# A change to a kernel

A Trainium2 kernel in raw Bass. Each change is traced through the code before it is run; then its result is given, and at the end why.

## The inputs

From the reference program:

~~~python
kernel_name = 'mk_adj_preln_d1_adj_r2_001c57'
_drawn_inputs = setup_inputs
def setup_inputs(seed: int=0):
    np.random.seed(seed)
    _w = jnp.asarray
    def _rec_inputs():
        import jax
        import jax.numpy as jnp
        _gk = jax.random.key(seed)
        x = 7.22e-05 + 1 * jax.random.normal(jax.random.fold_in(_gk, 1), (32, 256, 1024), jnp.float32)
        _a = jax.random.bernoulli(jax.random.fold_in(_gk, 2), 0.03125, (256, 256))
        _a = jnp.logical_or(_a, jnp.swapaxes(_a, -1, -2))
        _a = jnp.logical_or(_a, jnp.eye(256, dtype=bool))
        _af = _a.astype(jnp.float32)
        _af = _af * jax.random.uniform(jax.random.fold_in(_gk, 3), (256, 256), jnp.float32, 0.05, 0.0885215)
        adj = _af
        return (x, adj)
    x, adj = _rec_inputs()
    def _L0_gnn_setup():
        import jax, jax.numpy as jnp
        import numpy as np
        B, S, N = (8, 256, 1024)
        HID = 256
        K = 8
        def _construct_adj(x, k):
            Bn, Sn, Nn = x.shape
            fv = x.mean(axis=1)
            nf = fv / jnp.linalg.norm(fv, axis=1, keepdims=True)
            sim = nf[:, :, None] * nf[:, None, :]
            kk = min(k, Nn - 1)
            _, idx = jax.lax.top_k(sim, kk + 1)
            idx = idx[..., 1:]
            b_ix = jnp.arange(Bn)[:, None, None]
            r_ix = jnp.arange(Nn)[None, :, None]
            adj = jnp.zeros((Bn, Nn, Nn), x.dtype).at[b_ix, r_ix, idx].set(1.0)
            adj = jnp.maximum(adj, jnp.swapaxes(adj, 1, 2))
            d = jnp.arange(Nn)
            adj = adj.at[:, d, d].set(1.0)
            return adj
        def _gc(x, adj, W, b):
            deg = adj.sum(axis=2, keepdims=True)
            deg = jnp.where(deg == 0, jnp.ones_like(deg), deg)
            h = x @ W.T + b
            return jnp.einsum('bij,bjh->bih', adj / deg, h)
        key = jax.random.key(seed)
        k0, k1, k2 = jax.random.split(key, 3)
        x = jax.random.normal(k0, (B, S, N), jnp.float32)
        W1 = jax.random.normal(k1, (HID, S), jnp.float32) * 0.02
        b1 = jnp.zeros((HID,), jnp.float32)
        W2 = jax.random.normal(k2, (S, HID), jnp.float32) * 0.02
        b2 = jnp.zeros((S,), jnp.float32)
        return {'x': x, 'W1': W1, 'b1': b1, 'W2': W2, 'b2': b2}
    _L0_gnn_all = _L0_gnn_setup()
    _L0_gnn_in = {k: v for k, v in _L0_gnn_all.items() if k in ('b1', 'b2')}
    del _L0_gnn_all
    return {'x': x, 'adj': adj, 'L0_gnn_b1': _L0_gnn_in['b1'], 'L0_gnn_b2': _L0_gnn_in['b2']}
def setup_inputs(seed=0):
    import zlib
    import numpy as np
    out = dict(_drawn_inputs(seed))
    spreads = {'L0_gnn_b1': (0.0, 0.341), 'L0_gnn_b2': (0.0, 0.1)}
    factors = {}
    for name, (base, spread) in spreads.items():
        noise = np.random.default_rng([zlib.crc32(name.encode()), seed]).standard_normal(out[name].shape)
        drawn = base * np.exp(spread * noise) if base else spread * noise
        out[name] = jnp.asarray(drawn.astype(out[name].dtype))
    for name, factor in factors.items():
        out[name] = (out[name] * factor).astype(out[name].dtype)
    return out
~~~

## The kernel

This version passes the check below. Parts that the changes do not touch are left out, as marked.

~~~python
from contextlib import ExitStack
import numpy as np
import concourse.bass as bass
from concourse import mybir
F32 = mybir.dt.float32
F32R = mybir.dt.float32r
BF16 = mybir.dt.bfloat16
U32 = mybir.dt.uint32
ALU = mybir.AluOpType
ACT = mybir.ActivationFunctionType
AX_X = mybir.AxisListType.X
P = 128
KF = 2
S = KF * P
N = 1024
H = 512
G = 4
NX = 4
NR = 4
NH = 7
LEAD = 7
RB = 8
K_TOP = 8
NCLS = 8
NSRC = 9
T_MARK = -1e-30
M_MARK = -4.0
PAST = -5.0
BIG = -(2.0 ** 120)
C_COMMON, C_STATIC = 4, 6
# ... lines 31 to 35 left out
    own = 1.0 - np.diag(adj)
    return adj, own
COLS = {}
def constants(n_groups):
    adj, own = class_tables()
# ... lines 41 to 43 left out
    base = np.zeros((P, n_groups))
    for k in range(n_groups):
        base[:, k] = (k * G + quad) * N + np.where((row >= 8) & (row < 16), row - 7, 0)
    parts = [
# ... lines 48 to 50 left out
        ("adj", np.tile(adj.reshape(1, -1), (P, 1))),
        ("keep_own", np.tile(keep_own.reshape(1, -1), (P, 1))),
        ("own", np.tile(own[None], (P, 1))),
        ("adj_common", np.tile(adj[None, :, C_COMMON] * D0, (P, 1))),
        ("adj_static", np.tile(adj[None, :, C_STATIC], (P, 1))),
# ... lines 56 to 62 left out
    at = 0
# ... lines 64 to 73 left out
def build(nc, x, x_t, w_t, b1, b2, small, staged, out):
    NB = x.shape[0]
    LAST = NB - 1
    GROUPS = NB // G
    S_WID = small.shape[1]
    with ExitStack() as ctx:
        def sb(name, shape, dt=F32):
            return ctx.enter_context(nc.sbuf_tensor(name, shape, dt))
        def pb(name, shape, dt=F32):
            return ctx.enter_context(nc.psum_tensor(name, shape, dt))
        def sem(name):
            return ctx.enter_context(nc.semaphore(name))
        xin = sb("xin", [P, NX, KF, N])
        res = sb("res", [P, NR, KF, N])
        hb = sb("hb", [P, NH, KF, N])
# ... lines 89 to 105 left out
        mv = sb("mv", [P, KF, 2])
        std = sb("std", [P, KF])
        rstd = sb("rstd", [P, KF, RB])
        nmean = sb("nmean", [P, KF, RB])
        h_tot = sb("h_tot", [P, KF, RB])
        best = sb("best", [P, 8])
        first = sb("first", [P, 8])
        found = sb("found", [P, 8], U32)
        picked = sb("picked", [P, 8])
        node = sb("node", [P, 1])
        rows = sb("rows", [P, 1], U32)
        xg = sb("xg", [P, S])
        hg = sb("hg", [P, KF, G, 16])
        h_sel = sb("h_sel", [P, KF, G, 2])
        cnt = sb("cnt", [P, 1])
        cnt_d = sb("cnt_d", [P, G * NCLS])
        cnt_b = sb("cnt_b", [P, G, NCLS])
        mix = sb("mix", [P, 2, G, NCLS, NSRC])
        deg = sb("deg", [P, G, NCLS])
        rdeg = sb("rdeg", [P, 2, G, NCLS])
        rdeg2 = sb("rdeg2", [P, 2, G])
        src1 = sb("src1", [P, KF, G, NCLS])
        pre = sb("pre", [P, KF, G, NCLS])
        src2 = sb("src2", [P, KF, 2 * G, NSRC])
        beta = sb("beta", [P, 2, KF, G, 2])
        prod = sb("prod", [P, KF, NCLS, NSRC])
# ... lines 132 to 135 left out
        aux = pb("aux", [P, 2 * H])
        V2 = aux[:, 0:S]
        XT = aux[:, H:H + S].rearrange("p (k q e) -> p k q e", k=KF, q=G)
        X1 = aux[:, H + S:H + S + KF * G * NCLS].rearrange("p (m g c) -> p m g c", m=KF, g=G)
        NBC = aux[:, 2 * H - G * NCLS:2 * H]
        def c_(name):
            a, b = COLS[name]
            return cst[:, a:b]
        def half_of(h):
            return slice(h * H, h * H + H)
        x_loaded = [sem(f"x_loaded{i}") for i in range(NX)]
# ... lines 147 to 154 left out
        mask_ready = sem("mask_ready")
        stats_ready = sem("stats_ready")
        std_ready = sem("std_ready")
        norm_ready = sem("norm_ready")
        h_ready = sem("h_ready")
        fv_done = sem("fv_done")
        fv_copied = sem("fv_copied")
        zero_ready = sem("zero_ready")
        code_ready = sem("code_ready")
        onehot_ready = sem("onehot_ready")
        rows_ready = sem("rows_ready")
        gathered = sem("gathered")
        xt_done = sem("xt_done")
        cntd_ready = sem("cntd_ready")
        cnt_done = sem("cnt_done")
        cnt_copied = sem("cnt_copied")
        deg_ready = sem("deg_ready")
        mix_ready = sem("mix_ready")
        src1_ready = sem("src1_ready")
        x1_done = sem("x1_done")
        beta_ready = sem("beta_ready")
# ... lines 176 to 178 left out
        r_ready = sem("r_ready")
        rhi_ready = sem("rhi_ready")
        rlo_ready = sem("rlo_ready")
        src3_ready = sem("src3_ready")
        v2_done = sem("v2_done")
        vhi_ready = sem("vhi_ready")
        tab_ready = sem("tab_ready")
# ... lines 186 to 190 left out
        dve_pick = sem("dve_pick")
        dve_deg = sem("dve_deg")
        dve_gnorm = sem("dve_gnorm")
        dve_pre = sem("dve_pre")
        dve_prod = sem("dve_prod")
        pool_group = sem("pool_group")
        block = ctx.enter_context(nc.Block())
        def nth(b, h):
            return 2 * b + h + 1
        def pair1(b, h):
            i = (h if b == 0 else 4 * b - 1 + 2 * h) % 3
            return ps[2 * i:2 * i + 2]
# ... lines 203 to 242 left out
        def _(act):
            def root(b):
                act.wait_ge(stats_ready, b + 1)
                nc.scalar.activation(std[:], mv[:, :, 1], ACT.Sqrt, bias=c_("eps")).then_inc(std_ready, 1)
            def normalise(b, kf):
                a, e = b % NH, b % RB
                if kf == 0:
                    act.wait_ge(norm_ready, b + 1)
                    if b >= NH:
                        act.wait_ge(hlo_ready, nth(b - NH, 1))
                last = nc.scalar.activation(
                    hb[:, a, kf], xin[:, b % NX, kf], ACT.Relu, bias=nmean[:, kf, e:e + 1],
                    scale=rstd[:, kf, e:e + 1], accum_out=h_tot[:, kf, e:e + 1])
                if kf == KF - 1:
                    last.then_inc(h_ready, 1)
            def take_sums(k):
                act.wait_ge(fv_done, k + 1)
                if k > 0:
                    act.wait_ge(code_ready, 2 * k)
                nc.scalar.activation(fv[:, 1:N], aux[:, 0:N - 1], ACT.Copy).then_inc(fv_copied, 1)
                nc.scalar.activation(fv[:, 0:1], aux[:, N - 1:N], ACT.Copy).then_inc(fv_copied, 1)
            def split_h(b, h):
                n = half_of(h)
                act.wait_ge(h_ready, b + 1)
                if b > 0:
                    act.wait_ge(l1_done, 2 * nth(b - 1, h))
                nc.scalar.activation(h_hi[:, :, n], hb[:, b % NH, :, n], ACT.Copy).then_inc(hhi_ready, 1)
# ... lines 270 to 290 left out
            def split_r(b, h):
                n = half_of(h)
                act.wait_ge(r_ready, 2 * nth(b, h))
                if b > 0:
                    act.wait_ge(l2_done, 2 * nth(b - 1, h))
                nc.scalar.activation(r_hi[:, :, n], r[:, :, n], ACT.Copy).then_inc(rhi_ready, 1)
            act.wait_ge(small_loaded, 16)
            for b in range(G):
# ... lines 299 to 301 left out
                if b == 1:
                    act.wait_ge(w_loaded, 16)
                    nc.scalar.activation(w_hi[:], w[:], ACT.Copy).then_inc(whi_ready, 1)
                if b == 2:
                    split_h(0, 0)
            split_h(0, 1)
            root(G)
            take_sums(0)
            normalise(G, 0)
            normalise(G, 1)
            for b in (G + 1, G + 2):
                root(b)
                if b < LEAD - 1:
                    normalise(b, 0)
                    normalise(b, 1)
            for t in range(-1, LAST):
                if t + LEAD < NB:
                    normalise(t + LEAD, 0)
                    normalise(t + LEAD, 1)
                relu(t + 1, 0)
                split_r(t + 1, 0)
                if t + 2 < NB:
                    split_h(t + 2, 0)
                relu(t + 1, 1)
                split_r(t + 1, 1)
                if t >= 0 and t % G == 0 and t // G + 1 < GROUPS:
                    take_sums(t // G + 1)
                if t + 2 < NB:
                    split_h(t + 2, 1)
                if t + LEAD + 1 < NB:
                    root(t + LEAD + 1)
        @block.gpsimd
        def _(pool):
            def split_h(b, h):
                n = half_of(h)
                pool.wait_ge(hhi_ready, nth(b, h))
                nc.gpsimd.tensor_tensor(h_lo[:, :, n], hb[:, b % NH, :, n], h_hi[:, :, n].bitcast(F32),
                                        ALU.subtract).then_inc(hlo_ready, 1)
            def split_r(b, h):
                n = half_of(h)
                pool.wait_ge(rhi_ready, nth(b, h))
                nc.gpsimd.tensor_tensor(r_lo[:, :, n], r[:, :, n], r_hi[:, :, n].bitcast(F32),
                                        ALU.subtract).then_inc(rlo_ready, 1)
            def gather(k):
                pool.wait_ge(rows_ready, k + 1)
                if k > 0:
                    pool.wait_ge(xt_done, k)
                nc.gpsimd.indirect_dma_start(
                    out=xg[:], out_offset=None, in_=x_t,
                    in_offset=bass.IndirectOffsetOnAxis(ap=rows[:, 0:1], axis=0)).then_inc(gathered, 16)
            def tables(k):
                gp = k % 2
                mx = mix[:, gp, :, :, 0:NCLS]
                shape = [P, G, NCLS, NCLS]
                pool.wait_ge(deg_ready, k + 1)
                nc.gpsimd.tensor_tensor(
                    mx[:, :, :, C_STATIC], c_("adj_static").unsqueeze(1).broadcast_to([P, G, NCLS]),
                    deg[:, :, C_STATIC].unsqueeze(2).broadcast_to([P, G, NCLS]),
                    ALU.mult).then_inc(pool_group, 1)
                nc.gpsimd.tensor_copy(mx[:, :, :, C_COMMON],
                                      c_("adj_common").unsqueeze(1).broadcast_to([P, G, NCLS])).then_inc(pool_group, 1)
                pool.wait_ge(pool_group, 4 * k + 2)
                nc.gpsimd.tensor_tensor(
                    mx, mx, c_("keep_own").rearrange("p (c s) -> p c s", c=NCLS).unsqueeze(1).broadcast_to(shape),
# ... lines 366 to 372 left out
            nc.gpsimd.tensor_copy(mask[:].rearrange("p g n -> p (g n)"), r[:, 0, 0:G * P]).then_inc(mask_ready, 1)
            pool.wait_ge(whi_ready, 1)
            nc.gpsimd.tensor_tensor(w_lo[:], w[:], w_hi[:].bitcast(F32), ALU.subtract).then_inc(wlo_ready, 1)
            split_h(0, 0)
            split_h(0, 1)
            gather(0)
            tables(0)
            for t in range(-1, LAST):
                k, s = t // G + 1, t % G
                grouping = t >= 0 and k < GROUPS
                split_r(t + 1, 0)
                if t + 2 < NB:
                    split_h(t + 2, 0)
                if grouping and s == 1:
                    gather(k)
                if grouping and s == 3:
                    tables(k)
                split_r(t + 1, 1)
                if t + 2 < NB:
                    split_h(t + 2, 1)
        @block.tensor
        def _(pe):
            def column_sums(k):
                pe.wait_ge(h_ready, G * k + G)
                for h in range(2):
                    n = half_of(h)
                    for kf in range(KF):
                        for q in range(G):
                            last = nc.tensor.matmul(
                                aux[32 * q:32 * q + 32, n], c_("ones")[:, 0:32], hb[:, (G * k + q) % NH, kf, n],
                                start=(kf == 0), stop=(kf == KF - 1), tile_position=(0, 32 * q))
                last.then_inc(fv_done, 1)
            def transposes(k):
                pe.wait_ge(gathered, 16 * (k + 1))
                pe.wait_ge(fv_copied, 2 * k + 2)
                for kf in range(KF):
                    last = nc.tensor.matmul(aux[:, H + kf * P:H + kf * P + P], xg[:, kf * P:kf * P + P], c_("ident"),
                                            start=True, stop=True, skip_group_check=True)
                last.then_inc(xt_done, 1)
            def spread_counts(k):
                pe.wait_ge(cntd_ready, k + 1)
                nc.tensor.matmul(NBC, c_("ones"), cnt_d[:], start=True, stop=True,
                                 skip_group_check=True).then_inc(cnt_done, 1)
            def class_values(k):
                pe.wait_ge(src1_ready, k + 1)
                for m in range(KF):
                    for kf in range(KF):
                        last = nc.tensor.matmul(X1[:, m].rearrange("p g c -> p (g c)"), w[:, kf, m * P:m * P + P],
                                                src1[:, kf].rearrange("p g c -> p (g c)"),
                                                start=(kf == 0), stop=(kf == KF - 1), skip_group_check=True)
                last.then_inc(x1_done, 1)
# ... lines 424 to 429 left out
            def product_lo(bank, mov, n):
                for m in range(KF):
                    for kf in range(KF):
                        nc.tensor.matmul(bank[m][:], w_hi[:, kf, m * P:m * P + P], mov[:, kf, n],
                                         start=False, stop=False, skip_group_check=True)
            def layer1(b, h, between=None):
# ... lines 436 to 442 left out
                elif b > 0:
                    pe.wait_ge(out_ready, 2 * nth(b - 1, 0))
                product_hi(bank, h_hi, n)
                if between is not None:
                    between()
                pe.wait_ge(hlo_ready, nth(b, h))
                product_lo(bank, h_lo, n)
                pe.wait_ge(onehot_ready, b // G + 1)
                for m in range(KF):
                    nc.tensor.matmul(bank[m][:], mask[:, b % G], onehot[:, (b // G) % 2, n],
                                     start=False, stop=True, skip_group_check=True).then_inc(l1_done, 1)
            def layer2(b, h):
                n = half_of(h)
                bank = pair2(b, h)
                pe.wait_ge(rhi_ready, nth(b, h))
                product_hi(bank, r_hi, n)
                pe.wait_ge(rlo_ready, nth(b, h))
                product_lo(bank, r_lo, n)
            def class_terms(b):
                pe.wait_ge(src3_ready, b + 1)
                k = min(b // G + 1, GROUPS - 1)
                if b % G > 0:
                    pe.wait_ge(fv_copied, 2 * k + 2)
                a = 96 - 32 * (b % G)
                for kf in range(KF):
                    last = nc.tensor.matmul(V2, src3[:, kf, a:a + P], w[:, kf],
                                            start=(kf == 0), stop=(kf == KF - 1), skip_group_check=True)
                last.then_inc(v2_done, 1)
            def add_terms(b, h):
                n = half_of(h)
                bank = pair2(b, h)
                pe.wait_ge(tab_ready, b + 1)
                for m in range(KF):
                    nc.tensor.matmul(bank[m][:], tab[:, m * P:m * P + P], onehot[:, (b // G) % 2, n],
                                     start=False, stop=True, skip_group_check=True).then_inc(l2_done, 1)
            pe.wait_ge(small_loaded, 16)
            column_sums(0)
            pe.wait_ge(mask_ready, 1)
            pe.wait_ge(wlo_ready, 1)
            transposes(0)
            spread_counts(0)
            class_values(0)
            for t in range(-1, LAST):
                k, s = t // G + 1, t % G
                grouping = t >= 0 and k < GROUPS
                def terms():
                    if t >= 0:
                        class_terms(t)
                layer1(t + 1, 0, terms)
                if t >= 0:
                    add_terms(t, 0)
                    layer2(t, 1)
                    add_terms(t, 1)
                if grouping and s == 2:
                    transposes(k)
                    spread_counts(k)
                layer1(t + 1, 1)
                if grouping and s == 0:
                    column_sums(k)
                layer2(t + 1, 0)
                if grouping and s == 2:
                    class_values(k)
            class_terms(LAST)
            add_terms(LAST, 0)
            layer2(LAST, 1)
            add_terms(LAST, 1)
        @block.vector
        def _(dve):
            def moments(b):
# ... lines 512 to 518 left out
                for kf in range(KF):
                    last = nc.vector.bn_aggr(mv[:, kf], stats[:, kf].rearrange("p a b -> p (a b)"))
                last.then_inc(stats_ready, 1)
            def scales(b):
                e = b % RB
                dve.wait_ge(std_ready, b + 1)
                nc.vector.reciprocal(rstd[:, :, e], std[:]).then_inc(dve_rstd, 1)
                dve.wait_ge(dve_rstd, b + 1)
                nc.vector.scalar_tensor_tensor(nmean[:, :, e], mv[:, :, 0], -1.0, rstd[:, :, e],
                                               ALU.mult, ALU.mult).then_inc(norm_ready, 1)
            def top_first(k):
                nc.vector.memset(fv[:, N:], PAST)
                dve.wait_ge(fv_copied, 2 * k + 2)
                nc.vector.max(best[:], fv[:, 0:N]).then_inc(dve_top, 1)
                nc.vector.tensor_scalar(code[:], fv[:, 0:N], 0.0, 4.0, ALU.is_equal, ALU.add).then_inc(zero_ready, 1)
            def top_next(k):
                dve.wait_ge(dve_top, 5 * k + 1)
                nc.vector.tensor_copy(first[:, 0:1], best[:, 0:1]).then_inc(dve_top, 1)
                dve.wait_ge(dve_top, 5 * k + 2)
                nc.vector.match_replace(fv[:], first[:], fv[:], T_MARK).then_inc(dve_top, 1)
                dve.wait_ge(zero_ready, k + 1)
                nc.vector.tensor_scalar(code[:, 1:K_TOP + 1], code[:, 1:K_TOP + 1], 2.0, None, ALU.add)
                dve.wait_ge(dve_top, 5 * k + 3)
                nc.vector.max(best[:], fv[:, 0:N]).then_inc(dve_top, 1)
            def top_rows(k):
                dve.wait_ge(dve_top, 5 * k + 4)
                nc.vector.max_index(found[:], best[:], fv[:, 0:N]).then_inc(dve_pick, 1)
                dve.wait_ge(dve_pick, 3 * k + 1)
                nc.vector.tensor_tensor(picked[:], found[:], c_("pick_k"), ALU.mult).then_inc(dve_pick, 1)
                dve.wait_ge(dve_pick, 3 * k + 2)
                nc.vector.tensor_reduce(node[:], picked[:], AX_X, ALU.add).then_inc(dve_pick, 1)
                if k > 0:
                    dve.wait_ge(gathered, 16 * k)
                dve.wait_ge(dve_pick, 3 * k + 3)
                nc.vector.tensor_tensor(rows[:], node[:], c_("base")[:, k:k + 1], ALU.add).then_inc(rows_ready, 1)
            def top_mark(k):
                nc.vector.match_replace(fv[:, 0:N], best[:], fv[:, 0:N], M_MARK).then_inc(dve_top, 1)
            def codes(k):
                dve.wait_ge(dve_top, 5 * k + 5)
                nc.vector.scalar_tensor_tensor(code_r[:, 0:N - 1], fv[:, 1:N], 0.0, code[:, 1:N], ALU.min,
                                               ALU.add).then_inc(code_ready, 1)
                nc.vector.scalar_tensor_tensor(code_r[:, N - 1:N], fv[:, 0:1], 0.0, code[:, 0:1], ALU.min,
                                               ALU.add).then_inc(code_ready, 1)
            def group_onehot(k):
                dve.wait_ge(code_ready, 2 * k + 2)
                nc.vector.tensor_scalar(onehot[:, k % 2], code_r[:], c_("cls"), None, ALU.is_equal, ALU.add,
                                        accum_out=cnt[:]).then_inc(onehot_ready, 1)
                dve.wait_ge(onehot_ready, k + 1)
                nc.vector.tensor_scalar(cnt_d[:], c_("pick_n"), cnt[:], None, ALU.mult).then_inc(cntd_ready, 1)
            def group_degrees(k):
                gp = k % 2
                shape = [P, G, NCLS, NCLS]
                mx = mix[:, gp, :, :, 0:NCLS]
                dve.wait_ge(cnt_done, k + 1)
                nc.vector.tensor_copy(cnt_b[:].rearrange("p g c -> p (g c)"), NBC).then_inc(cnt_copied, 1)
                dve.wait_ge(cnt_copied, k + 1)
                nc.vector.tensor_tensor(
                    mx, c_("adj").rearrange("p (c s) -> p c s", c=NCLS).unsqueeze(1).broadcast_to(shape),
                    cnt_b[:].unsqueeze(2).broadcast_to(shape), ALU.mult).then_inc(dve_deg, 1)
                dve.wait_ge(dve_deg, 3 * k + 1)
                nc.vector.tensor_reduce(deg[:], mx, AX_X, ALU.add).then_inc(dve_deg, 1)
                dve.wait_ge(dve_deg, 3 * k + 2)
                nc.vector.tensor_tensor(deg[:], deg[:], c_("own").unsqueeze(1).broadcast_to([P, G, NCLS]),
                                        ALU.add).then_inc(dve_deg, 1)
                dve.wait_ge(dve_deg, 3 * k + 3)
                nc.vector.reciprocal(rdeg[:, gp], deg[:]).then_inc(deg_ready, 1)
                dve.wait_ge(deg_ready, k + 1)
                nc.vector.tensor_tensor(rdeg2[:, gp], rdeg[:, gp, :, C_STATIC], rdeg[:, gp, :, C_STATIC], ALU.mult)
            def group_gathered(k):
                e = slice(G * (k % 2), G * (k % 2) + G)
                shape = [P, KF, G, 16]
                dve.wait_ge(xt_done, k + 1)
                nc.vector.tensor_tensor(hg[:], XT[:, :, :, 0:16], rstd[:, :, e].unsqueeze(3).broadcast_to(shape),
                                        ALU.mult).then_inc(dve_gnorm, 1)
                dve.wait_ge(dve_gnorm, 4 * k + 1)
                nc.vector.tensor_tensor(hg[:], hg[:], nmean[:, :, e].unsqueeze(3).broadcast_to(shape),
                                        ALU.add).then_inc(dve_gnorm, 1)
                dve.wait_ge(dve_gnorm, 4 * k + 2)
                nc.vector.tensor_scalar(hg[:], hg[:], 0.0, None, ALU.max).then_inc(dve_gnorm, 1)
                dve.wait_ge(dve_gnorm, 4 * k + 3)
                nc.vector.tensor_reduce(
                    h_sel[:].rearrange("p k q s -> p (k q s)"),
                    hg[:].rearrange("p k q (s e) -> p (k q s) e", s=2), AX_X, ALU.add).then_inc(dve_gnorm, 1)
            def group_sources(k):
                gp = k % 2
                e = slice(G * gp, G * gp + G)
                dve.wait_ge(dve_gnorm, 4 * k + 4)
                dve.wait_ge(h_ready, G * k + G)
                for c, sums in ((slice(0, 4), h_tot[:, :, e]), (slice(4, 8, 2), h_sel[:, :, :, 0]),
                                (slice(5, 8, 2), h_sel[:, :, :, 1])):
                    n = len(range(*c.indices(NCLS)))
                    last = nc.vector.tensor_tensor(
                        src1[:, :, :, c], rdeg[:, gp, :, c].unsqueeze(1).broadcast_to([P, KF, G, n]),
                        sums.unsqueeze(3).broadcast_to([P, KF, G, n]), ALU.mult)
                last.then_inc(src1_ready, 1)
            def group_biases(k):
                gp = k % 2
                e = slice(G * gp, G * gp + G)
# ... lines 617 to 624 left out
                nc.vector.tensor_tensor(
                    beta[:, gp], pre[:, :, :, C_COMMON:NCLS:2],
                    rdeg[:, gp, :, C_COMMON:NCLS:2].unsqueeze(1).broadcast_to([P, KF, G, 2]),
                    ALU.mult).then_inc(beta_ready, 1)
            def class_terms(b):
                e, gp, g = b % RB, (b // G) % 2, b % G
                shape = [P, KF, NCLS, NSRC]
                dve.wait_ge(r_ready, 2 * nth(b, 1))
                dve.wait_ge(mix_ready, b // G + 1)
                nc.vector.tensor_tensor(
                    prod[:], src2[:, :, e].unsqueeze(2).broadcast_to(shape),
                    mix[:, gp, g].unsqueeze(1).broadcast_to(shape), ALU.mult).then_inc(dve_prod, 1)
                dve.wait_ge(dve_prod, b + 1)
                for dup in range(2):
                    last = nc.vector.tensor_reduce(src3[:, :, 96 + 8 * dup:104 + 8 * dup], prod[:], AX_X, ALU.add)
                last.then_inc(src3_ready, 1)
            def table(b):
                dve.wait_ge(v2_done, b + 1)
                nc.vector.tensor_copy(v_hi[:], V2).then_inc(vhi_ready, 1)
                dve.wait_ge(vhi_ready, b + 1)
                nc.vector.scalar_tensor_tensor(tab[:], v_hi[:].bitcast(F32), c_("less"), V2,
                                               ALU.mult, ALU.add).then_inc(tab_ready, 1)
            def finish(b, h):
                n = half_of(h)
                bank = pair2(b, h)
                if h == 0:
                    dve.wait_ge(res_loaded[b % NR], 16 * (b // NR + 1))
                for m in range(KF):
                    dve.wait_ge(l2_done, 2 * nth(b, h) - 1 + m)
                    nc.vector.scalar_tensor_tensor(res[:, b % NR, m, n], bank[m][:], bias2[:, m:m + 1],
                                                   res[:, b % NR, m, n], ALU.add, ALU.add).then_inc(out_ready, 1)
            nc.vector.memset(src3[:], 0.0)
            nc.vector.memset(first[:], PAST)
            moments(0)
            scales(0)
            dve.wait_ge(small_loaded, 16)
            for b in range(1, G + 1):
                moments(b)
                scales(b)
            top_first(0)
            top_next(0)
            top_rows(0)
            top_mark(0)
            codes(0)
            group_onehot(0)
            moments(G + 1)
            group_degrees(0)
            group_gathered(0)
            group_sources(0)
            scales(G + 1)
            moments(G + 2)
            group_biases(0)
            scales(G + 2)
            for t in range(-1, NB):
                k, s = t // G + 1, t % G
                grouping = t >= 0 and k < GROUPS
                if t >= 0:
                    table(t)
                if grouping and s == 1:
                    top_next(k)
                if grouping and s == 2:
                    group_onehot(k)
                if t >= 0:
                    finish(t, 0)
                if t + LEAD + 1 < NB:
                    moments(t + LEAD + 1)
                if t >= 0:
                    finish(t, 1)
                if grouping and s == 1:
                    top_rows(k)
                    top_mark(k)
                if grouping and s == 2:
                    group_degrees(k)
                    group_gathered(k)
                    group_sources(k)
                if t + 1 < NB:
                    class_terms(t + 1)
                if t + LEAD + 1 < NB:
                    scales(t + LEAD + 1)
                if grouping and s == 0:
                    top_first(k)
                if grouping and s == 1:
                    codes(k)
                if grouping and s == 2:
                    group_biases(k)
def kernel(x, adj, L0_gnn_b1, L0_gnn_b2):
    import concourse.bacc as bacc
    from concourse.bass_utils import run_bass_kernel_spmd
# ... lines 713 to 724 left out
    ins = [nc.dram_tensor(name, a.shape, F32, kind="ExternalInput").ap() for name, a in arrays.items()]
    out = nc.dram_tensor("out", arrays["x"].shape, F32, kind="ExternalOutput").ap()
# ... lines 727 to 730 left out
~~~

## The check

Each version is built for the chip and then run in the instruction-level simulator with its race detector on. The run must end, and the outputs must be finite and agree with the reference within bounds. A version can fail by a data race, a semaphore race, a deadlock, NaN or inf, wrong values, a read of memory that it has not written, or a refusal by the build. The simulator fills memory that was never written with NaN and refuses most reads of bytes that still belong to an earlier tile.

## Change 1, to the kernel above

~~~diff
--- before.py
+++ after.py
@@ -17,8 +17,8 @@
 G = 4
 NX = 4
 NR = 4
-NH = 7
-LEAD = 7
+NH = 8
+LEAD = 8
 RB = 8
 K_TOP = 8
 NCLS = 8
@@ -109,19 +109,16 @@
         nmean = sb("nmean", [P, KF, RB])
         h_tot = sb("h_tot", [P, KF, RB])
         best = sb("best", [P, 8])
+        dst = sb("dst", [P, G])
         first = sb("first", [P, 8])
         found = sb("found", [P, 8], U32)
         picked = sb("picked", [P, 8])
         node = sb("node", [P, 1])
         rows = sb("rows", [P, 1], U32)
         xg = sb("xg", [P, S])
-        hg = sb("hg", [P, KF, G, 16])
-        h_sel = sb("h_sel", [P, KF, G, 2])
         cnt = sb("cnt", [P, 1])
         cnt_d = sb("cnt_d", [P, G * NCLS])
-        cnt_b = sb("cnt_b", [P, G, NCLS])
         mix = sb("mix", [P, 2, G, NCLS, NSRC])
-        deg = sb("deg", [P, G, NCLS])
         rdeg = sb("rdeg", [P, 2, G, NCLS])
         rdeg2 = sb("rdeg2", [P, 2, G])
         src1 = sb("src1", [P, KF, G, NCLS])
@@ -137,6 +134,11 @@
         V2 = aux[:, 0:S]
         XT = aux[:, H:H + S].rearrange("p (k q e) -> p k q e", k=KF, q=G)
         X1 = aux[:, H + S:H + S + KF * G * NCLS].rearrange("p (m g c) -> p m g c", m=KF, g=G)
+        at = H + S + KF * G * NCLS
+        DEG = aux[:, at:at + G * NCLS].rearrange("p (g c) -> p g c", g=G)
+        RDS = aux[:, at + 32:at + 32 + G]
+        SUMS = aux[:, at + 40:at + 40 + KF * G * 3].rearrange("p (k s g) -> p k s g", k=KF, s=3)
+        PICK = aux[:, at + 64:at + 64 + K_TOP]
         NBC = aux[:, 2 * H - G * NCLS:2 * H]
         def c_(name):
             a, b = COLS[name]
@@ -167,7 +169,6 @@
         xt_done = sem("xt_done")
         cntd_ready = sem("cntd_ready")
         cnt_done = sem("cnt_done")
-        cnt_copied = sem("cnt_copied")
         deg_ready = sem("deg_ready")
         mix_ready = sem("mix_ready")
         src1_ready = sem("src1_ready")
@@ -179,6 +180,7 @@
         r_ready = sem("r_ready")
         rhi_ready = sem("rhi_ready")
         rlo_ready = sem("rlo_ready")
+        prod_ready = sem("prod_ready")
         src3_ready = sem("src3_ready")
         v2_done = sem("v2_done")
         vhi_ready = sem("vhi_ready")
@@ -192,9 +194,16 @@
         dve_deg = sem("dve_deg")
         dve_gnorm = sem("dve_gnorm")
         dve_pre = sem("dve_pre")
-        dve_prod = sem("dve_prod")
         pool_group = sem("pool_group")
         block = ctx.enter_context(nc.Block())
+        def sums_of(t):
+            if t == 0:
+                return 1
+            k = (t + 1) // G + 1
+            return k if t > 0 and (t + 1) % G == 0 and k < GROUPS else None
+        def group_at(t, step):
+            k = (t + 1) // G + 1
+            return k if t >= 0 and (t + 1) % G == step and k < GROUPS else None
         def nth(b, h):
             return 2 * b + h + 1
         def pair1(b, h):
@@ -302,32 +311,45 @@
                 if b == 1:
                     act.wait_ge(w_loaded, 16)
                     nc.scalar.activation(w_hi[:], w[:], ACT.Copy).then_inc(whi_ready, 1)
-                if b == 2:
-                    split_h(0, 0)
+            split_h(0, 0)
+            take_sums(0)
             split_h(0, 1)
-            root(G)
-            take_sums(0)
-            normalise(G, 0)
-            normalise(G, 1)
-            for b in (G + 1, G + 2):
+            root(4)
+            normalise(4, 0)
+            normalise(4, 1)
+            root(5)
+            relu(0, 0)
+            split_r(0, 0)
+            relu(0, 1)
+            split_r(0, 1)
+            split_h(1, 0)
+            normalise(5, 0)
+            normalise(5, 1)
+            split_h(1, 1)
+            for b in (6, 7):
                 root(b)
-                if b < LEAD - 1:
+                if b == 6:
                     normalise(b, 0)
                     normalise(b, 1)
-            for t in range(-1, LAST):
-                if t + LEAD < NB:
-                    normalise(t + LEAD, 0)
-                    normalise(t + LEAD, 1)
+            for t in range(LAST):
+                ahead = t + LEAD if t > 0 else LEAD - 1
+                if ahead < NB:
+                    normalise(ahead, 0)
+                    normalise(ahead, 1)
                 relu(t + 1, 0)
                 split_r(t + 1, 0)
                 if t + 2 < NB:
                     split_h(t + 2, 0)
                 relu(t + 1, 1)
                 split_r(t + 1, 1)
-                if t >= 0 and t % G == 0 and t // G + 1 < GROUPS:
-                    take_sums(t // G + 1)
+                if sums_of(t) is not None:
+                    take_sums(sums_of(t))
                 if t + 2 < NB:
                     split_h(t + 2, 1)
+                if t == 0:
+                    root(LEAD)
+                    normalise(LEAD, 0)
+                    normalise(LEAD, 1)
                 if t + LEAD + 1 < NB:
                     root(t + LEAD + 1)
         @block.gpsimd
@@ -356,7 +378,7 @@
                 pool.wait_ge(deg_ready, k + 1)
                 nc.gpsimd.tensor_tensor(
                     mx[:, :, :, C_STATIC], c_("adj_static").unsqueeze(1).broadcast_to([P, G, NCLS]),
-                    deg[:, :, C_STATIC].unsqueeze(2).broadcast_to([P, G, NCLS]),
+                    dst[:].unsqueeze(2).broadcast_to([P, G, NCLS]),
                     ALU.mult).then_inc(pool_group, 1)
                 nc.gpsimd.tensor_copy(mx[:, :, :, C_COMMON],
                                       c_("adj_common").unsqueeze(1).broadcast_to([P, G, NCLS])).then_inc(pool_group, 1)
@@ -377,23 +399,44 @@
             split_h(0, 1)
             gather(0)
             tables(0)
+            def products(b):
+                e, gp, g = b % RB, (b // G) % 2, b % G
+                shape = [P, KF, NCLS, NSRC]
+                pool.wait_ge(mix_ready, b // G + 1)
+                pool.wait_ge(r_ready, 2 * nth(b, 1))
+                if b > 0:
+                    pool.wait_ge(src3_ready, b)
+                nc.gpsimd.tensor_tensor(
+                    prod[:], src2[:, :, e].unsqueeze(2).broadcast_to(shape),
+                    mix[:, gp, g].unsqueeze(1).broadcast_to(shape), ALU.mult).then_inc(prod_ready, 1)
             for t in range(-1, LAST):
-                k, s = t // G + 1, t % G
-                grouping = t >= 0 and k < GROUPS
                 split_r(t + 1, 0)
-                if t + 2 < NB:
+                if t >= 0 and t + 2 < NB:
                     split_h(t + 2, 0)
-                if grouping and s == 1:
-                    gather(k)
-                if grouping and s == 3:
-                    tables(k)
+                if group_at(t, 2) is not None:
+                    gather(group_at(t, 2))
+                if t > 0 and (t + 1) % G == 0:
+                    tables((t + 1) // G)
+                products(t + 1)
                 split_r(t + 1, 1)
+                if t == -1:
+                    split_h(1, 0)
                 if t + 2 < NB:
                     split_h(t + 2, 1)
         @block.tensor
         def _(pe):
+            def first_sums():
+                for q in range(G):
+                    pe.wait_ge(h_ready, q + 1)
+                    for h in range(2):
+                        for kf in range(KF):
+                            last = nc.tensor.matmul(
+                                aux[32 * q:32 * q + 32, half_of(h)], c_("ones")[:, 0:32], hb[:, q, kf, half_of(h)],
+                                start=(kf == 0), stop=(kf == KF - 1), tile_position=(0, 32 * q))
+                last.then_inc(fv_done, 1)
             def column_sums(k):
                 pe.wait_ge(h_ready, G * k + G)
+                pe.wait_ge(beta_ready, k)
                 for h in range(2):
                     n = half_of(h)
                     for kf in range(KF):
@@ -447,6 +490,9 @@
                     between()
                 pe.wait_ge(hlo_ready, nth(b, h))
                 product_lo(bank, h_lo, n)
+            def masks(b, h):
+                n = half_of(h)
+                bank = pair1(b, h)
                 pe.wait_ge(onehot_ready, b // G + 1)
                 for m in range(KF):
                     nc.tensor.matmul(bank[m][:], mask[:, b % G], onehot[:, (b // G) % 2, n],
@@ -460,9 +506,8 @@
                 product_lo(bank, r_lo, n)
             def class_terms(b):
                 pe.wait_ge(src3_ready, b + 1)
-                k = min(b // G + 1, GROUPS - 1)
-                if b % G > 0:
-                    pe.wait_ge(fv_copied, 2 * k + 2)
+                k = min(b // G + 1, GROUPS - 1) if b > 0 else 0
+                pe.wait_ge(fv_copied, 2 * k + 2)
                 a = 96 - 32 * (b % G)
                 for kf in range(KF):
                     last = nc.tensor.matmul(V2, src3[:, kf, a:a + P], w[:, kf],
@@ -476,32 +521,35 @@
                     nc.tensor.matmul(bank[m][:], tab[:, m * P:m * P + P], onehot[:, (b // G) % 2, n],
                                      start=False, stop=True, skip_group_check=True).then_inc(l2_done, 1)
             pe.wait_ge(small_loaded, 16)
-            column_sums(0)
-            pe.wait_ge(mask_ready, 1)
+            first_sums()
             pe.wait_ge(wlo_ready, 1)
+            layer1(0, 0)
+            layer1(0, 1)
             transposes(0)
             spread_counts(0)
             class_values(0)
-            for t in range(-1, LAST):
-                k, s = t // G + 1, t % G
-                grouping = t >= 0 and k < GROUPS
+            pe.wait_ge(mask_ready, 1)
+            masks(0, 0)
+            masks(0, 1)
+            layer2(0, 0)
+            for t in range(LAST):
                 def terms():
-                    if t >= 0:
-                        class_terms(t)
+                    if t > 0 and (t + 1) % G == 0:
+                        class_values((t + 1) // G)
+                    class_terms(t)
                 layer1(t + 1, 0, terms)
-                if t >= 0:
-                    add_terms(t, 0)
-                    layer2(t, 1)
-                    add_terms(t, 1)
-                if grouping and s == 2:
-                    transposes(k)
-                    spread_counts(k)
+                masks(t + 1, 0)
+                add_terms(t, 0)
+                layer2(t, 1)
+                add_terms(t, 1)
+                if group_at(t, 3) is not None:
+                    transposes(group_at(t, 3))
+                    spread_counts(group_at(t, 3))
                 layer1(t + 1, 1)
-                if grouping and s == 0:
-                    column_sums(k)
+                masks(t + 1, 1)
+                if sums_of(t) is not None:
+                    column_sums(sums_of(t))
                 layer2(t + 1, 0)
-                if grouping and s == 2:
-                    class_values(k)
             class_terms(LAST)
             add_terms(LAST, 0)
             layer2(LAST, 1)
@@ -524,8 +572,10 @@
                 dve.wait_ge(std_ready, b + 1)
                 nc.vector.reciprocal(rstd[:, :, e], std[:]).then_inc(dve_rstd, 1)
                 dve.wait_ge(dve_rstd, b + 1)
-                nc.vector.scalar_tensor_tensor(nmean[:, :, e], mv[:, :, 0], -1.0, rstd[:, :, e],
-                                               ALU.mult, ALU.mult).then_inc(norm_ready, 1)
+                for kf in range(KF):
+                    last = nc.vector.tensor_scalar(nmean[:, kf, e:e + 1], rstd[:, kf, e:e + 1], mv[:, kf, 0:1], -1.0,
+                                                   ALU.mult, ALU.mult)
+                last.then_inc(norm_ready, 1)
             def top_first(k):
                 nc.vector.memset(fv[:, N:], PAST)
                 dve.wait_ge(fv_copied, 2 * k + 2)
@@ -543,14 +593,16 @@
             def top_rows(k):
                 dve.wait_ge(dve_top, 5 * k + 4)
                 nc.vector.max_index(found[:], best[:], fv[:, 0:N]).then_inc(dve_pick, 1)
-                dve.wait_ge(dve_pick, 3 * k + 1)
-                nc.vector.tensor_tensor(picked[:], found[:], c_("pick_k"), ALU.mult).then_inc(dve_pick, 1)
-                dve.wait_ge(dve_pick, 3 * k + 2)
+                dve.wait_ge(dve_pick, 4 * k + 1)
+                nc.vector.tensor_copy(PICK, found[:]).then_inc(dve_pick, 1)
+                dve.wait_ge(dve_pick, 4 * k + 2)
+                nc.vector.tensor_tensor(picked[:], PICK, c_("pick_k"), ALU.mult).then_inc(dve_pick, 1)
+                dve.wait_ge(dve_pick, 4 * k + 3)
                 nc.vector.tensor_reduce(node[:], picked[:], AX_X, ALU.add).then_inc(dve_pick, 1)
                 if k > 0:
                     dve.wait_ge(gathered, 16 * k)
-                dve.wait_ge(dve_pick, 3 * k + 3)
-                nc.vector.tensor_tensor(rows[:], node[:], c_("base")[:, k:k + 1], ALU.add).then_inc(rows_ready, 1)
+                dve.wait_ge(dve_pick, 4 * k + 4)
+                nc.vector.tensor_scalar(rows[:], node[:], c_("base")[:, k:k + 1], None, ALU.add).then_inc(rows_ready, 1)
             def top_mark(k):
                 nc.vector.match_replace(fv[:, 0:N], best[:], fv[:, 0:N], M_MARK).then_inc(dve_top, 1)
             def codes(k):
@@ -567,49 +619,51 @@
                 nc.vector.tensor_scalar(cnt_d[:], c_("pick_n"), cnt[:], None, ALU.mult).then_inc(cntd_ready, 1)
             def group_degrees(k):
                 gp = k % 2
+                e = slice(G * gp, G * gp + G)
                 shape = [P, G, NCLS, NCLS]
                 mx = mix[:, gp, :, :, 0:NCLS]
                 dve.wait_ge(cnt_done, k + 1)
-                nc.vector.tensor_copy(cnt_b[:].rearrange("p g c -> p (g c)"), NBC).then_inc(cnt_copied, 1)
-                dve.wait_ge(cnt_copied, k + 1)
                 nc.vector.tensor_tensor(
                     mx, c_("adj").rearrange("p (c s) -> p c s", c=NCLS).unsqueeze(1).broadcast_to(shape),
-                    cnt_b[:].unsqueeze(2).broadcast_to(shape), ALU.mult).then_inc(dve_deg, 1)
-                dve.wait_ge(dve_deg, 3 * k + 1)
-                nc.vector.tensor_reduce(deg[:], mx, AX_X, ALU.add).then_inc(dve_deg, 1)
-                dve.wait_ge(dve_deg, 3 * k + 2)
-                nc.vector.tensor_tensor(deg[:], deg[:], c_("own").unsqueeze(1).broadcast_to([P, G, NCLS]),
+                    NBC.rearrange("p (g c) -> p g c", g=G).unsqueeze(2).broadcast_to(shape),
+                    ALU.mult).then_inc(dve_deg, 1)
+                dve.wait_ge(dve_deg, 4 * k + 1)
+                nc.vector.tensor_reduce(DEG, mx, AX_X, ALU.add).then_inc(dve_deg, 1)
+                nc.vector.tensor_copy(SUMS[:, :, 0], h_tot[:, :, e])
+                dve.wait_ge(dve_deg, 4 * k + 2)
+                nc.vector.tensor_tensor(DEG, DEG, c_("own").unsqueeze(1).broadcast_to([P, G, NCLS]),
                                         ALU.add).then_inc(dve_deg, 1)
-                dve.wait_ge(dve_deg, 3 * k + 3)
-                nc.vector.reciprocal(rdeg[:, gp], deg[:]).then_inc(deg_ready, 1)
+                dve.wait_ge(dve_deg, 4 * k + 3)
+                nc.vector.reciprocal(RDS, DEG[:, :, C_STATIC]).then_inc(dve_deg, 1)
+                nc.vector.tensor_copy(dst[:], DEG[:, :, C_STATIC])
+                nc.vector.reciprocal(rdeg[:, gp], DEG).then_inc(deg_ready, 1)
+                dve.wait_ge(dve_deg, 4 * k + 4)
                 dve.wait_ge(deg_ready, k + 1)
-                nc.vector.tensor_tensor(rdeg2[:, gp], rdeg[:, gp, :, C_STATIC], rdeg[:, gp, :, C_STATIC], ALU.mult)
+                nc.vector.tensor_tensor(rdeg2[:, gp], RDS, rdeg[:, gp, :, C_STATIC], ALU.mult)
             def group_gathered(k):
                 e = slice(G * (k % 2), G * (k % 2) + G)
                 shape = [P, KF, G, 16]
+                hg = XT[:, :, :, 0:16]
                 dve.wait_ge(xt_done, k + 1)
-                nc.vector.tensor_tensor(hg[:], XT[:, :, :, 0:16], rstd[:, :, e].unsqueeze(3).broadcast_to(shape),
+                nc.vector.tensor_tensor(hg, hg, rstd[:, :, e].unsqueeze(3).broadcast_to(shape),
                                         ALU.mult).then_inc(dve_gnorm, 1)
                 dve.wait_ge(dve_gnorm, 4 * k + 1)
-                nc.vector.tensor_tensor(hg[:], hg[:], nmean[:, :, e].unsqueeze(3).broadcast_to(shape),
+                nc.vector.tensor_tensor(hg, hg, nmean[:, :, e].unsqueeze(3).broadcast_to(shape),
                                         ALU.add).then_inc(dve_gnorm, 1)
                 dve.wait_ge(dve_gnorm, 4 * k + 2)
-                nc.vector.tensor_scalar(hg[:], hg[:], 0.0, None, ALU.max).then_inc(dve_gnorm, 1)
+                nc.vector.tensor_scalar(hg, hg, 0.0, None, ALU.max).then_inc(dve_gnorm, 1)
                 dve.wait_ge(dve_gnorm, 4 * k + 3)
-                nc.vector.tensor_reduce(
-                    h_sel[:].rearrange("p k q s -> p (k q s)"),
-                    hg[:].rearrange("p k q (s e) -> p (k q s) e", s=2), AX_X, ALU.add).then_inc(dve_gnorm, 1)
+                for s in range(2):
+                    last = nc.vector.tensor_reduce(SUMS[:, :, 1 + s], hg[:, :, :, 8 * s:8 * s + 8], AX_X, ALU.add)
+                last.then_inc(dve_gnorm, 1)
             def group_sources(k):
                 gp = k % 2
-                e = slice(G * gp, G * gp + G)
                 dve.wait_ge(dve_gnorm, 4 * k + 4)
-                dve.wait_ge(h_ready, G * k + G)
-                for c, sums in ((slice(0, 4), h_tot[:, :, e]), (slice(4, 8, 2), h_sel[:, :, :, 0]),
-                                (slice(5, 8, 2), h_sel[:, :, :, 1])):
+                for c, s in ((slice(0, 4), 0), (slice(4, 8, 2), 1), (slice(5, 8, 2), 2)):
                     n = len(range(*c.indices(NCLS)))
                     last = nc.vector.tensor_tensor(
                         src1[:, :, :, c], rdeg[:, gp, :, c].unsqueeze(1).broadcast_to([P, KF, G, n]),
-                        sums.unsqueeze(3).broadcast_to([P, KF, G, n]), ALU.mult)
+                        SUMS[:, :, s].unsqueeze(3).broadcast_to([P, KF, G, n]), ALU.mult)
                 last.then_inc(src1_ready, 1)
             def group_biases(k):
                 gp = k % 2
@@ -627,14 +681,7 @@
                     rdeg[:, gp, :, C_COMMON:NCLS:2].unsqueeze(1).broadcast_to([P, KF, G, 2]),
                     ALU.mult).then_inc(beta_ready, 1)
             def class_terms(b):
-                e, gp, g = b % RB, (b // G) % 2, b % G
-                shape = [P, KF, NCLS, NSRC]
-                dve.wait_ge(r_ready, 2 * nth(b, 1))
-                dve.wait_ge(mix_ready, b // G + 1)
-                nc.vector.tensor_tensor(
-                    prod[:], src2[:, :, e].unsqueeze(2).broadcast_to(shape),
-                    mix[:, gp, g].unsqueeze(1).broadcast_to(shape), ALU.mult).then_inc(dve_prod, 1)
-                dve.wait_ge(dve_prod, b + 1)
+                dve.wait_ge(prod_ready, b + 1)
                 for dup in range(2):
                     last = nc.vector.tensor_reduce(src3[:, :, 96 + 8 * dup:104 + 8 * dup], prod[:], AX_X, ALU.add)
                 last.then_inc(src3_ready, 1)
@@ -658,55 +705,61 @@
             moments(0)
             scales(0)
             dve.wait_ge(small_loaded, 16)
-            for b in range(1, G + 1):
+            for b in range(1, G):
                 moments(b)
                 scales(b)
+            moments(4)
             top_first(0)
             top_next(0)
             top_rows(0)
+            scales(4)
             top_mark(0)
             codes(0)
             group_onehot(0)
-            moments(G + 1)
             group_degrees(0)
             group_gathered(0)
             group_sources(0)
-            scales(G + 1)
-            moments(G + 2)
+            moments(5)
             group_biases(0)
-            scales(G + 2)
-            for t in range(-1, NB):
-                k, s = t // G + 1, t % G
-                grouping = t >= 0 and k < GROUPS
-                if t >= 0:
-                    table(t)
-                if grouping and s == 1:
-                    top_next(k)
-                if grouping and s == 2:
-                    group_onehot(k)
-                if t >= 0:
-                    finish(t, 0)
-                if t + LEAD + 1 < NB:
-                    moments(t + LEAD + 1)
-                if t >= 0:
-                    finish(t, 1)
-                if grouping and s == 1:
-                    top_rows(k)
-                    top_mark(k)
-                if grouping and s == 2:
-                    group_degrees(k)
-                    group_gathered(k)
-                    group_sources(k)
+            scales(5)
+            moments(6)
+            class_terms(0)
+            scales(6)
+            moments(7)
+            scales(7)
+            for t in range(NB):
+                if t > 0 and (t + 1) % G == 0 and (t + 1) // G < GROUPS:
+                    group_biases((t + 1) // G)
+                table(t)
+                if group_at(t, 3) is not None:
+                    group_onehot(group_at(t, 3))
+                finish(t, 0)
+                ahead = t + LEAD + 1 if t > 0 else LEAD
+                if ahead < NB:
+                    moments(ahead)
+                if t > 0 and group_at(t, 1) is not None:
+                    top_first(group_at(t, 1))
+                finish(t, 1)
+                if t > 0 and group_at(t, 1) is not None:
+                    top_next(group_at(t, 1))
+                if group_at(t, 2) is not None:
+                    top_rows(group_at(t, 2))
+                    top_mark(group_at(t, 2))
+                if group_at(t, 3) is not None:
+                    group_degrees(group_at(t, 3))
+                    group_gathered(group_at(t, 3))
+                    group_sources(group_at(t, 3))
                 if t + 1 < NB:
                     class_terms(t + 1)
-                if t + LEAD + 1 < NB:
-                    scales(t + LEAD + 1)
-                if grouping and s == 0:
-                    top_first(k)
-                if grouping and s == 1:
-                    codes(k)
-                if grouping and s == 2:
-                    group_biases(k)
+                if ahead < NB:
+                    scales(ahead)
+                if t == 0:
+                    moments(LEAD + 1)
+                    scales(LEAD + 1)
+                    top_first(1)
+                    top_next(1)
+                if group_at(t, 2) is not None:
+                    codes(group_at(t, 2))
 def kernel(x, adj, L0_gnn_b1, L0_gnn_b2):
     import concourse.bacc as bacc
     from concourse.bass_utils import run_bass_kernel_spmd
~~~

### Trace

1. The hunks in order.
- Constants: NH and LEAD go from 7 to 8, so hb has eight slots.
- Buffers: dst is added; hg, h_sel, cnt_b and deg leave SBUF.
- aux views: DEG, RDS, SUMS and PICK are new in PSUM.
- Semaphores: cnt_copied and dve_prod go, prod_ready comes. sums_of and group_at are new.
- ACT: new prologue, and t=0 is special.
- Pool: tables reads dst; products(b) moves here from DVE.
- PE: first_sums, masks split from layer1, column_sums waits beta_ready, new placement of group work.
- DVE: nmean by tensor_scalar, PICK copy, degrees and gathered rows in PSUM, new schedule.

2. Do the new aux views overlap? XT is columns 512..767 and X1 is 768..831, so at=832. DEG is 832..863, RDS 864..867, SUMS 872..895 (2·4·3=24), PICK 896..903, NBC 992..1023. They are disjoint, and all lie in aux's second bank. V2 (0..255) is in the first.

3. Is each PSUM operand legal? The Trainium skill's PSUM page allows VectorE one PSUM tensor input and asks for 4-byte writes.
- `NBC...` pairs with c_("adj"); `DEG, DEG, c_("own")` reads one PSUM tensor.
- `RDS, rdeg[...]`, `hg, hg, rstd`, `PICK, c_("pick_k")` and rdeg with SUMS each have one.
- All PSUM outputs are fp32. `tensor_copy(PICK, found[:])` converts U32 to fp32.
- Pool reads only dst, mix, src2 and prod, all in SBUF.

4. Can DVE meet PE or ACT in aux's second bank?
- PICK(k) is touched after fv_copied 2k+2, so ACT's reads are over. PE's next write there is transposes(k), which waits gathered, hence rows_ready, hence after PICK's read.
- spread_counts(k) follows in PE order. DVE's degree work starts at cnt_done k+1, and PE writes are in issue order per the skill, so the transposes are finished.
- class_values waits src1_ready, incremented after the last SUMS read and after the RDS read.
- group_biases reads X1 (body partly left out). column_sums(k+1) waits `beta_ready, k` with its own index, so for k=1 value 1 and for k=2 value 2: the previous group's biases are done. No overlap remains.

5. V2 against column sums: sums_of gives k=1 at t=0, k=2 at t=3, k=7 at t=23. column_sums follows add_terms(t,0), which waits tab_ready t+1, so table(t) has read V2. class_terms(1) then waits fv_copied 4, class_terms(4) waits 6, and class_terms(31) waits 16 for k=7. Each awaited take_sums has its column_sums earlier in PE order. class_terms(3) waits only for k=1 and precedes column_sums(2). Closed.

6. hb with eight slots: column_sums(1) reads slots 4..7 and needs h_ready 8. ACT runs normalise(7) first at t=0, and scales(7) is in DVE's prologue. column_sums(2) at t=3 needs h_ready 12; normalise(11) is first at t=3, using scales(11) from DVE t=2. Overwrites: normalise(8) into slot 0 comes after take_sums(0) and waits hlo_ready 2; normalise(12), t=4, comes after take_sums(2).

7. RB=8 rings: group 1 reads rstd, nmean and h_tot slots 4..7 at DVE t=2, biases at t=3 start. scales(12) is at the end of t=3, and normalise(12) waits norm_ready 13. For k=2, reads at t=6 and t=7 precede scales(16) at t=7's end. The removed h_ready wait in group_sources is covered: fv_copied 2k+2 follows fv_done, which follows h_ready 4k+4.

8. The prologue for deadlock. DVE runs moments 0..4, then waits fv_copied 2. ACT does split_h(0,0), which needs h_ready 1, then take_sums(0); PE's first_sums needs h_ready 4, met.
- root(4) uses stats_ready 5, normalise(4) norm_ready 5 from scales(4), after top_rows(0).
- PE does layer1(0,0) and layer1(0,1), using hlo from Pool, then transposes(0). Pool reaches gather(0) after both split_h, rows_ready being 1.
- degrees, sources, moments(5) and group_biases(0) follow; root(5) gets stats_ready 6. masks raise l1_done, relu(0,·) runs, products(0) gets r_ready 4, DVE class_terms(0) follows, then scales(6).
- root(6) waits on moments(6), which is before class_terms(0). root(7) waits on moments(7), after scales(6). There is no cycle in the printed lines; relu, load_x and part of layer1 are left out.

9. Trip t=0: PE's class_terms(0) needs src3_ready 1, met. Pool's products(1) needs relu(1,1), hence masks(1,1), whose hlo was made by split_h(1,1) at t=-1. ACT reaches take_sums(1), then split_h(2,1), root(8), normalise(8). DVE after class_terms(1) does scales(8), then moments(9); root(9) follows. top_first(1) needs fv_copied 4, available.
 std is safe, since every moments(b) follows scales(b-1) on DVE.

10. Middle trips: at t=1 Pool's gather(1) waits rows_ready 2, from DVE after finish(1,1). That needs rlo(1,1), made at Pool t=0, and hlo(2,0), also from t=0. At t=3 group_biases(1) precedes table(3), and PE's terms() runs class_values(1) before class_terms(3), so neither blocks the other. Last groups: group_at(26,3)=7, tables and class_values at t=27 give 7, and t=31 gives 8, excluded.

11. products on Pool: prod is overwritten only after `src3_ready, b`; DVE reads after prod_ready b+1. mix has its mix_ready wait, covering the GPSIMD page's warning. mix[0] is rewritten at DVE t=6, after prod_ready 4 was awaited. The src2 writers are in left-out lines; r_ready is the same gate as before.

12. Counters: dve_deg has four increments (mult, reduce, add, RDS) and waits to 4k+4. dve_pick has four: max_index, copy, mult, reduce. dve_gnorm has four, one on the second reduce. dve_top stays at five. dst is written before the rdeg reciprocal that increments deg_ready; its next write, group_degrees(k+1), follows prod_ready waits that imply tables(k) ended.

13. Values: nmean = rstd·mean·(-1), as before. SUMS[:, :, 1+s] has shape [P,2,4], matching a reduce of [P,2,4,8]. first_sums opens each bank and quadrant once with kf=0, and the zero region is bank by quadrant, so the q tiles do not disturb one another. masks still ends each bank with stop=True; the matmuls between touch aux only, and the six ps banks rotate in unchanged order.

14. Space: hb grows by 8192 bytes per partition, 832 bytes are freed and 16 added. Lines 89 to 105 are left out, so the total cannot be formed; it remains a residual risk.

15. No fault was found. The riskiest new access is DVE working in aux's second bank; it is closed by `pe.wait_ge(beta_ready, k)` together with the src1_ready and gathered waits. The unseen SBUF total and left-out waits are what could still break it. The forecast is a pass.

Verdict before the run: it passes the check (chance of passing: 82 in 100).

### Result

The version passed the check. It also gave the right result on a Trainium2 chip.

## Why change 1 passed

A near version failed with a data race:

~~~text
PsumBankConflict: PSUM bank conflict (core 0): PE WRITE(aux) and the earlier Activation READ(aux) both use PSUM bank 6, partitions 0-31, and nothing orders them: the earlier instruction is Activation instruction #93 and engine PE is only synchronized with Activation instructions through #91.
Prior Instruction I-445 : ACT Activation wait:S[code_ready]>=4 out=[dt.float32@fv_set+1:[[1032, 128], [1, 1023]]] in=[dt.float32@aux_set:[[1024, 128], [1, 1023]], 0, 1, 0] func=ActivationFunctionType.Copy  update:S[fv_copied]++1
[cut]
~~~

From that version to this one:

~~~diff
--- before.py
+++ after.py
@@ -507,5 +507,5 @@
             def class_terms(b):
                 pe.wait_ge(src3_ready, b + 1)
-                k = 1 if 0 < b < G - 1 else 0 if b == 0 else min((b + 1) // G, GROUPS - 1)
+                k = min(b // G + 1, GROUPS - 1) if b > 0 else 0
                 pe.wait_ge(fv_copied, 2 * k + 2)
                 a = 96 - 32 * (b % G)
~~~

The place where this could most easily break is bank reuse in `aux`. `column_sums(k)` fills both halves, ACT reads them in `take_sums(k)`, and PE then writes `V2 = aux[:, 0:S]` in `class_terms`. Only `pe.wait_ge(fv_copied, 2 * k + 2)` orders that write after the read.

In this schedule `sums_of(3)` is 2, so `column_sums(2)` runs at t=3 and the next `V2` write is `class_terms(4)`. The passing line gives `4 // G + 1 = 2`, so PE waits for 6.

The near version's `min((b + 1) // G, GROUPS - 1)` gives 1 for b=4, 5 and 6. PE then waits for 4, which group 1 already met.

The message agrees: the read waits `code_ready>=4`, which is `take_sums(2)`, and its 1023-column copy to `fv` at +1 is the first activation. The PE write is likely the first matmul of `class_terms(4)`; the message says only `PE WRITE(aux)`. `src3_ready` does not help, since it reaches back only to `relu(4, 1)`, which ACT issues before `take_sums(2)`.

The rule, that two engines must not touch one bank and quadrant unordered, comes from the message and the Trainium skill's PSUM page.

The trace in hindsight. The forecast was right. Step 5 decided it: `class_terms(4)` waits 6, the very value the near version lowered to 4. Step 15 instead ranked the second bank and `beta_ready` as riskiest; those reasons hold too.

Step 13 is false at "the matmuls between touch aux only": `layer1(0, 1)` stands between `layer1(0, 0)` and `masks(0, 0)`. By `pair1` it writes `ps[2:4]`, while the open groups are in `ps[0:2]`, so nothing breaks.

Step 3 misstates the operands of Pool: `products` writes `prod`, which DVE reads, and Pool also reads constants and the operands of `split_h` and `split_r`. No printed Pool operand is in `aux`, so the conclusion stands.

Steps 4, 8, 11 and 14 leaned on left-out lines: the body of `group_biases`; `relu`, `load_x` and part of `layer1`; the end of `tables` and the `src2` writers; the SBUF total. The result settles the space and prologue deadlock doubts.

To carry over. When a reschedule moves a PSUM bank's fill to another trip, recompute for each later overwrite which fill last preceded it, and check that its wait names that fill's read, especially at the first overwrite after each fill.
